# A change to a kernel

A Trainium2 kernel in raw Bass. Each change is traced through the code before it is run; then its result is given, and at the end why.

## The inputs

From the reference program:

~~~python
kernel_name = 'mk_gps_d2_gnn_r8_571f91'
~~~

The reference program's inputs, by name, type and shape:

~~~text
x: float32 [6250, 256]
src: int32 [206250]
dst: int32 [206250]
L0_gnn_Wq: float32 [256, 256]
L0_gnn_bq: float32 [256]
L0_gnn_Wk: float32 [256, 256]
L0_gnn_bk: float32 [256]
L0_gnn_Wv: float32 [256, 256]
L0_gnn_bv: float32 [256]
L0_gnn_Wo: float32 [256, 256]
L0_gnn_bo: float32 [256]
L0_mix_W_qkv: float32 [256, 768]
L0_mix_b_qkv: float32 [768]
L0_mix_W_out: float32 [256, 256]
L0_mix_b_out: float32 [256]
L0_ffn_W1: float32 [256, 1024]
L0_ffn_b1: float32 [1024]
L0_ffn_Wg: float32 [1024, 8]
L0_ffn_bg: float32 [8]
L0_ffn_Wd: float32 [8, 1024, 256]
L0_ffn_bd: float32 [8, 256]
L1_gnn_W_left: float32 [512, 256]
L1_gnn_b_left: float32 [256]
L1_gnn_W_right: float32 [256, 256]
L1_mix_Wq: float32 [256, 256]
L1_mix_bq: float32 [256]
L1_mix_Wk: float32 [256, 256]
L1_mix_bk: float32 [256]
L1_mix_Wv: float32 [256, 256]
L1_mix_bv: float32 [256]
L1_mix_Wfc: float32 [256, 256]
L1_mix_bfc: float32 [256]
L1_ffn_W_gat: float32 [256, 16]
L1_ffn_att_src: float32 [4, 4]
L1_ffn_att_dst: float32 [4, 4]
L1_ffn_b_gat: float32 [16]
L1_ffn_ln_gamma: float32 [16]
L1_ffn_ln_beta: float32 [16]
L1_ffn_W1: float32 [4, 256, 512]
L1_ffn_b1: float32 [4, 512]
L1_ffn_W2: float32 [4, 512, 256]
L1_ffn_b2: float32 [4, 256]
L1_ffn_edge_index: int32 [2, 131072]
~~~

## The kernel

This version passes the check below. Parts that the changes do not touch are left out, as marked.

~~~python
from contextlib import ExitStack
import numpy as np
import concourse.bass as bass
from concourse import mybir
ALU = mybir.AluOpType
ACT = mybir.ActivationFunctionType
F32 = mybir.dt.float32
BF16 = mybir.dt.bfloat16
I32 = mybir.dt.int32
AX = mybir.AxisListType
P = 128
N = 6250
C = 256
NT = 50
# ... lines 15 to 25 left out
def after_dma(eng, sem, t, per=1):
    wait_reg(eng, sem, (t + 1 + PRIME) * (16 * per))
def loaded(eng, sem, t, s, per=1, slots=2):
    wait_reg(eng, sem, (t - s) * (16 * per // slots) + 16 * per)
class Chain:
    def __init__(self, eng, sem, per):
        self.eng, self.sem, self.per = eng, sem, per
# ... lines 33 to 66 left out
def semaphores(nc, c, before="", after=""):
    held = []
    def sem(name):
        held.append(nc.alloc_semaphore(before + name + after))
        return held[-1]
# ... lines 72 to 80 left out
def row_of(ap):
    return ap.rearrange("(a n) -> a n", a=1)
def prime(sp, sems, dma_sems=()):
# ... lines 84 to 93 left out
        sem = semaphores(nc, c)
# ... lines 95 to 141 left out
BLK = 13
LA = 1612
NBA = LA // BLK
HEADS = 8
DK = C // HEADS
NSUP = 806
STEP = 2 * P
NSTEP = 856
SC = 7
NSP = SC * P
CS = 8
CT = 2 * CS
NCH = NSTEP // CS
TW = 3 * P + 1
D33 = DK + 1
VW = HEADS * D33
KW = C + VW
class LaneLists:
# ... lines 160 to 164 left out
        sb = lambda name, shape, dt=F32: c.enter_context(nc.sbuf_tensor("l_" + name, shape, dt))
# ... lines 166 to 173 left out
        self.same_done, self.kept = sem("l_same_done"), sem("l_kept")
# ... lines 175 to 182 left out
    def keep(self, sp):
        sp.wait_ge(self.in_done, 64)
        sp.wait_ge(self.same_done, 1)
        sp.dma_start(self.k.SRCL, self.k.srci[:]).then_inc(self.kept, 16)
        sp.dma_start(self.k.SAMEL, self.k.same[:]).then_inc(self.kept, 16)
        sp.wait_ge(self.kept, 32)
# ... lines 189 to 191 left out
    def dve_start(self, dve):
        k, dstf = self.k, self.dstf
        link = self.link = Chain(dve, self.dve_done, None)
# ... lines 195 to 202 left out
        dve.tensor_tensor(k.same[:, 1:LA], dstf[:, 1:LA], dstf[:, 0:LA - 1], ALU.is_equal).then_inc(self.same_done, 1)
# ... lines 204 to 225 left out
def project_nodes(nc, k, w):
    W3 = 6 * C
    with ExitStack() as c:
        sb = lambda name, shape, dt=F32: c.enter_context(nc.sbuf_tensor(name, shape, dt))
        sem = semaphores(nc, c)
# ... lines 231 to 268 left out
        q2_done, acc_done = sem("q2_done"), sem("acc_done")
# ... lines 270 to 273 left out
        tiles = [var_ready, rstd_ready, xn_done, xT_ps, xT_sb, proj_done, evac_done, mean_done, sq_done,
# ... lines 275 to 301 left out
        def _(sp):
# ... lines 303 to 307 left out
            for tile, src, o, n in [(braw, w["L0_gnn_bq"], 0, C), (braw, w["L0_gnn_bk"], C, C), (braw, w["L0_gnn_bv"], 2 * C, C),
                                    (bcat, w["L0_mix_b_qkv"], 3 * C, 3 * C)]:
                sp.dma_start(tile[:, o:o + n], src.partition_broadcast(P)).then_inc(w_in, 16)
# ... lines 311 to 339 left out
        def _(dve):
# ... lines 341 to 388 left out
            dve.tensor_copy(bcat[:, 0:3 * C].rearrange("p (g h d) -> p g h d", g=3, h=HEADS), by_head(braw[:])).then_inc(w_turned, 1)
# ... lines 390 to 398 left out
            dve.tensor_scalar(cn[:], cr[:], 1e-12, float(np.sqrt(N)), ALU.max, ALU.mult).then_inc(fin, 1)
# ... lines 400 to 406 left out
        def _(act):
            step = Chain(act, act_step, 2)
            def head(t, s):
                after(act, xT_ps, t)
                after(act, proj_done, t - 1)
                act.activation(xT[:], psT[:], ACT.Copy).then_inc(xT_sb, 1)
# ... lines 413 to 426 left out
        def _(pe):
# ... lines 428 to 442 left out
            def tail(t, s, fill):
# ... lines 444 to 451 left out
                last.then_inc(acc_done, 1)
# ... lines 453 to 464 left out
def rank_nodes(nc, k, cnt, nt, length, start, pos_i, inc_i, tag):
    with ExitStack() as c:
        sb = lambda name, shape, dt=F32: c.enter_context(nc.sbuf_tensor(name + tag, shape, dt))
        sem = semaphores(nc, c, after=tag)
# ... lines 469 to 473 left out
        psA = c.enter_context(nc.psum_tensor("psA" + tag, [P, 512], F32))
        psB = c.enter_context(nc.psum_tensor("psB" + tag, [P, 512], F32))
        summed, step = sem("summed"), sem("rank_step")
# ... lines 477 to 505 left out
def at(eng, sem, c, per, i):
    v = c * per + i + 1
    if not isinstance(v, int) or v > 0:
        wait_reg(eng, sem, v)
def plan_steps(nc, k, w):
    with ExitStack() as c:
        sb = lambda name, shape, dt=F32: c.enter_context(nc.sbuf_tensor("p_" + name, shape, dt))
        sem = semaphores(nc, c, before="p_")
# ... lines 514 to 521 left out
        a_i, bsc_i = sb("a_i", [P, SC], I32), sb("bsc_i", [P, SC], I32)
        bsr, first = sb("bsr", [1, NSP]), sb("first", [1, NSP])
        ls, ld = sb("ls", [P, SC, STEP], I32), sb("ld", [P, SC, STEP], I32)
        lsf, ldf, rel = (sb(x, [P, SC, STEP]) for x in ("lsf", "ldf", "rel"))
# ... lines 526 to 528 left out
        flg = sb("flg", [P, SC, 2, 4])
        turned = sb("turned", [P, NSP, 2])
        turned_i = sb("turned_i", [P, NSP, 2], I32)
        psA = c.enter_context(nc.psum_tensor("p_psA", [P, 512], F32))
# ... lines 533 to 540 stand in the diff
        TT = 2 * NSP
        def on_steps(ap):
            return ap.rearrange("(c p) -> p c", p=P)
        def on_tiles(ap):
            return ap.rearrange("(c p g) -> p c g", p=P, g=2)
        @block.sync
        def _(sp):
# ... lines 548 to 550 left out
            sp.dma_start(row_of(k.SRCP[EA:NSUP * STEP]), pad[:, 0, :]).then_inc(copied, 16)
            sp.dma_start(row_of(k.DSTP[EA:NSUP * STEP]), pad[:, 1, :]).then_inc(copied, 16)
            sp.dma_start(row_of(k.DLAST[0:1]), none[:]).then_inc(ends_out, 16)
            sp.dma_start(row_of(k.DFIRST[TT:TT + 1]), none[:]).then_inc(ends_out, 16)
            sp.wait_ge(b_done, 2)
            sp.dma_start(on_steps(k.STEPB), bsc[:], allow_slow_non_contiguous=True).then_inc(steps_out, 16)
            sp.dma_start(on_steps(k.STEPI), bsc_i[:], allow_slow_non_contiguous=True).then_inc(steps_out, 16)
            sp.wait_ge(steps_out, 32)
            sp.dma_start(bsr[:], row_of(k.STEPB)).then_inc(steps_in, 16)
            sp.dma_start(k.step_i[:], row_of(k.STEPI)).then_inc(steps_in, 16)
            sp.wait_ge(ends_done, 2)
            sp.dma_start(on_tiles(k.DFIRST[0:TT]), df[:], allow_slow_non_contiguous=True).then_inc(ends_out, 16)
            sp.dma_start(on_tiles(k.DLAST[1:TT + 1]), dz[:], allow_slow_non_contiguous=True).then_inc(ends_out, 16)
# ... lines 564 to 571 stand in the diff
            sp.wait_ge(flags_done, 1)
            sp.dma_start(k.FLG.rearrange("(c p g) f -> p c (g f)", p=P, g=2), flg[:].rearrange("p c g f -> p c (g f)")).then_inc(kept, 16)
# ... lines 574 to 580 stand in the diff
            pool.memset(pad[:, 1, :], N).then_inc(padded, 1)
            pool.memset(none[:], -7.0).then_inc(padded, 1)
            pool.iota(sidx_i[:], [[P, SC]], 0, 1).then_inc(padded, 1)
            pool.memset(T3[:, :, 0:1], -BIG).then_inc(padded, 1)
# ... lines 585 to 587 left out
            for lst, tab in ((ld, k.DSTP), (ls, k.SRCP)):
                for j in range(SC):
                    pool.indirect_dma_start(lst[:, j, :], None, tab.rearrange("(a b) -> a b", b=STEP),
                                            bass.IndirectOffsetOnAxis(ap=a_i[:, j:j + 1], axis=0)).then_inc(gathered, 16)
        @block.tensor
        def _(pe):
            pe.matmul(psA[:, 0:NT], k.ones[:], k.cnt[:], start=True, stop=True).then_inc(summed, 1)
            for r in range(2):
                pe.wait_ge(lists_done, 1 + 2 * r)
                if r:
                    pe.wait_ge(turn_sb, 1)
                for i in range(2 * SC):
                    table = rel if r == 0 else lsf
# ... lines 601 to 603 left out
        def _(dve):
# ... lines 605 to 624 left out
            link(dve.tensor_tensor(cmp[:], sidx[:].unsqueeze(2).to_broadcast([P, SC, NT]),
                                   TI[:].unsqueeze(1).to_broadcast([P, SC, NT]), ALU.is_ge))
            link(dve.tensor_reduce(bs[:], cmp[:], AX.X, ALU.add))
            link(dve.tensor_tensor(cmp[:], cmp[:], dl[:].unsqueeze(1).to_broadcast([P, SC, NT]), ALU.mult))
            link(dve.tensor_reduce(xs[:], cmp[:], AX.X, ALU.add))
            link(dve.tensor_tensor(a[:], sidx[:], xs[:], ALU.subtract))
            dve.tensor_scalar(a_i[:], a[:], float(NSUP - 1), None, ALU.min).then_inc(a_done, 1)
            dve.tensor_scalar(bsc[:], bs[:], float(NT - 1), None, ALU.min).then_inc(b_done, 1)
            dve.wait_ge(b_done, 1)
# ... lines 634 to 641 stand in the diff
            dve.tensor_copy(df[:].rearrange("p c g -> p (c g)"), d[:, :, 0]).then_inc(ends_done, 1)
            dve.tensor_copy(dz[:].rearrange("p c g -> p (c g)"), d[:, :, P - 1]).then_inc(ends_done, 1)
            for j in range(SC):
                last = dve.tensor_scalar(rel[:, j, :], ldf[:, j, :], b128[:, j:j + 1], None, ALU.subtract)
            last.then_inc(lists_done, 1)
            dve.wait_ge(lists_done, 1)
# ... lines 648 to 651 left out
            dve.tensor_scalar(T3[:, :, P + 1:TW], T3[:, :, P + 1:TW], -BIG, None, ALU.mult).then_inc(lists_done, 1)
            dve.tensor_copy(lsf[:], ls[:]).then_inc(lists_done, 1)
# ... lines 654 to 664 left out
            dve.tensor_scalar(flg[:, :, :, 3], both[:], -1.0, None, ALU.add).then_inc(flags_done, 1)
# ... lines 666 to 674 left out
def window_masks(nc, k):
    with ExitStack() as c:
        sb = lambda name, shape, dt=F32: c.enter_context(nc.sbuf_tensor("wm_" + name, shape, dt))
        sem = semaphores(nc, c, before="wm_")
# ... lines 679 to 681 left out
        made, step = sem("made"), sem("step")
        block = c.enter_context(nc.Block())
        @block.gpsimd
        def _(pool):
            pool.iota(col_i[:], [[1, P]], 0, 0).then_inc(made, 1)
            pool.iota(part_i[:], [[1, 1]], 0, 1).then_inc(made, 1)
        @block.vector
        def _(dve):
            link = Chain(dve, step, None)
            link.start_once()
            dve.wait_ge(made, 2)
            link(dve.tensor_scalar(low_i[:], part_i[:], HEADS - 1, None, ALU.bitwise_and))
            link(dve.tensor_scalar(part_i[:], part_i[:], 3, None, ALU.logical_shift_right))
            link(dve.tensor_scalar(col_i[:], col_i[:], HEADS - 1, None, ALU.bitwise_and))
            link(dve.tensor_copy(low[:], low_i[:]))
            link(dve.tensor_copy(high[:], part_i[:]))
            link(dve.tensor_copy(colh[:], col_i[:]))
            link(dve.tensor_scalar(k.selh[:], k.iota[:, 0:HEADS], low[:, 0:1], None, ALU.is_equal))
            link(dve.tensor_scalar(k.maskj[:], k.iota[:, 0:CT], high[:, 0:1], None, ALU.is_equal))
            link(dve.tensor_scalar(k.selT[:], colh[0:HEADS, :], k.part[0:HEADS, 0:1], None, ALU.is_equal))
# ... lines 702 to 708 stand in the diff
        kv = sb("kv", [P, 2, CT, KW])
        oht = sb("oht", [P, 2, CT * P])
        oh = k.hold[:, 0:2 * CT * P].rearrange("p (s t n) -> p s t n", s=2, t=CT)
        t3 = k.hold[:, 2 * CT * P:2 * CT * P + 2 * TW].rearrange("p (s f) -> p s f", s=2)
# ... lines 713 to 719 stand in the diff
        R, E = (sb(n, [P, P]) for n in ("R", "E"))
        rhs1 = sb("rhs1", [P, 2, CT])
        xs, ys, rhs2 = sb("xs", [HEADS, CT + 1]), sb("ys", [HEADS, CT + 1]), sb("rhs2", [HEADS, 2, CT])
        junk, inr = sb("junk", [P, 2, CT]), sb("inr", [P, 2])
        fd, fx, gm, ohrow = sb("fd", [HEADS, 1]), sb("fx", [HEADS, 1]), sb("gm", [HEADS, HEADS]), sb("ohrow", [HEADS, P])
        psQ = c.enter_context(nc.psum_tensor("e_psQ", [P, 2, 4, C], F32))
        psA = c.enter_context(nc.psum_tensor("e_psA", [P, 2, 512], F32))
        psX = c.enter_context(nc.psum_tensor("e_psX", [P, 512], F32))
# ... lines 728 to 742 stand in the diff
        def chunks(eng, body):
            body(0, 0)
            body(1, 1)
            with eng.Fori(1, (NCH - 3) // 2) as j:
# ... lines 747 to 749 left out
                body(i, i % 2)
        def first_of(i):
            return isinstance(i, int) and i == 0
        def last_of(i):
# ... lines 754 to 763 stand in the diff
            def ahead(i, s):
                at(sp, q_ps, i - 2, 4, 3)
                sp.dma_start(oht[:, s, :], k.REL.rearrange("s e -> (s e)")[bass.ds(i * CT * P, CT * P)].partition_broadcast(P))\
# ... lines 767 to 781 stand in the diff
            def body(i, s):
                if inside(i + 2):
                    ahead(i + 2, s)
                if inside(i + 1):
                    behind(i + 1, 1 - s)
# ... lines 787 to 792 stand in the diff
                loaded(pool, idx_in[s], i, s)
                for g in range(4):
                    at(pool, agg_ps, i - 2, CS, 2 * g + 1)
                    for t in range(4 * g, 4 * g + 4):
                        pool.indirect_dma_start(kv[:, s, t, :], None, k.KV,
                                                bass.IndirectOffsetOnAxis(ap=idx[:, s, t:t + 1], axis=0)).then_inc(kv_in[s][g], 16)
# ... lines 799 to 833 stand in the diff
                                     acc[:, bass.ds(b[t // 2 % 4] + 1, 1), 0:C].rearrange("p a n -> p (a n)"), start=True, stop=True)
                last.then_inc(q_ps, 1)
            def turn_scores(i):
# ... lines 837 to 851 stand in the diff
                if g % 2 == 0:
                    b = windows(mybir.EngineType.PE, 2 * g, 4)
                expand(0, 0, g, b)
            turn_scores(0)
            b = windows(mybir.EngineType.PE, CS, 4)
            expand(1, 1, 0, b)
            expand(1, 1, 1, b)
            def body(i, s):
                more = inside(i + 1)
# ... lines 861 to 877 stand in the diff
                at(pe, pv_done, i - 1, 4, 3)
                pe.transpose(psP[:, 0:P], E[:], k.ident[:]).then_inc(p_ps, 1)
                if inside(i + 2):
                    b = windows(mybir.EngineType.PE, i * CS + 2 * CS, 4)
                    expand(i + 2, s, 0, b)
# ... lines 883 to 896 stand in the diff
            dve.memset(xs[:], -BIG).then_inc(set_done, 1)
            dve.memset(ys[:], -BIG).then_inc(set_done, 1)
            dve.wait_ge(set_done, 2)
            link = Chain(dve, x_step, LINKS)
            def score(i, s, g):
                tiles = slice(4 * g, 4 * g + 4)
                loaded(dve, kv_in[s][g], i, s, per=4)
                at(dve, q_ps, i, 4, g)
                dve.tensor_tensor(kv[:, s, tiles, 0:C], psQ[:, g % 2], kv[:, s, tiles, 0:C], ALU.mult).then_inc(mul_done, 1)
                at(dve, mul_done, i, 4, g)
                dve.tensor_reduce(S[:, tiles, :], kv[:, s, tiles, 0:C].rearrange("p t (h d) -> p t h d", h=HEADS), AX.X, ALU.add)\
                    .then_inc(s_done, 1)
            def scans(i, s):
# ... lines 910 to 913 left out
                dve.tensor_tensor(rhs1[:], k.maskj[:].unsqueeze(1).to_broadcast([P, 2, CT]),
                                  FL[:, P - 1:P + 1].unsqueeze(2).to_broadcast([P, 2, CT]), ALU.mult).then_inc(x1_done, 1)
            def carries(i, s):
# ... lines 917 to 921 left out
                dve.tensor_tensor(rhs2[:, 1, :], ys[:, 1:CT + 1], flg[:, s, 1:CT + 1, 0], ALU.add).then_inc(x2_done, 1)
# ... lines 923 to 939 left out
            def weigh(i, s, g):
                tiles = slice(4 * g, 4 * g + 4)
                v = kv[:, s, tiles, C:KW].rearrange("p t (h d) -> p t h d", h=HEADS)
                if g == 0:
                    at(dve, p_ps, i, 1, 0)
                p = psP[:, 4 * g * HEADS:(4 * g + 4) * HEADS].rearrange("p (t h) -> p t h", h=HEADS)\
                    .unsqueeze(3).to_broadcast([P, 4, HEADS, D33])
                dve.tensor_tensor(v, p, v, ALU.mult).then_inc(pv_done, 1)
            def correct(i, b):
                at(dve, fac_ps, i, 1, 0)
# ... lines 950 to 991 stand in the diff
                weigh(i, s, 0)
                correct(i, b)
# ... lines 994 to 1007 stand in the diff
    with ExitStack() as c:
        sb = lambda name, shape, dt=F32: c.enter_context(nc.sbuf_tensor(name + tag, shape, dt))
        sem = semaphores(nc, c, after=tag)
# ... lines 1011 to 1017 left out
        ends_in, step, exp_done, spread, turned, joined, stored, pool_set = (sem("j_" + n) for n in (
# ... lines 1019 to 1023 left out
        def _(sp):
            sp.dma_start(ends[:], table.rearrange("(p i) f -> p i f", i=length)[:, length - 1, :]).then_inc(ends_in, 16)
# ... lines 1026 to 1037 left out
        def _(dve):
            link = Chain(dve, step, None)
            link.start_once()
            dve.tensor_scalar(diag[:], k.ident[:], last_node, None, ALU.mult).then_inc(diag_done, 1)
# ... lines 1042 to 1046 left out
            for h in range(heads):
                if H:
                    m = D1 * H + h
                    dve.tensor_scalar(diag[:], k.ident[:], ends[:, m:m + 1], None, ALU.mult).then_inc(diag_done, 1)
# ... lines 1051 to 1055 left out
                    dve.wait_ge(exp_done, h + 1)
# ... lines 1057 to 1067 left out
        def _(act):
            if H:
                for h in range(H):
                    act.wait_ge(x_done, h + 1)
                    act.activation(X[:], X[:], ACT.Exp, scale=scale).then_inc(exp_done, 1)
        @block.tensor
        def _(pe):
            pe.wait_ge(diag_done, 1)
            pe.matmul(ps[:, 0:P], k.ones[:], diag[:], start=True, stop=True).then_inc(spread, 1)
            for h in range(heads):
                if H:
                    pe.wait_ge(diag_done, h + 2)
                    pe.matmul(ps[:, 0:P], k.ones[:], diag[:], start=True, stop=True).then_inc(spread, 1)
                pe.wait_ge(wm_done, h + 1)
                pe.transpose(psW[:, 0:P], X[:], k.ident[:]).then_inc(turned, 1)
# ... lines 1083 to 1088 left out
TG = EG // P
HG = 64
LG = EG // P + HG
HE = 4
SB = 8
class GatCount:
# ... lines 1095 to 1098 left out
        sb = lambda name, shape, dt=F32: c.enter_context(nc.sbuf_tensor("c_" + name, shape, dt))
# ... lines 1100 to 1127 left out
    def dve_start(self, dve):
        k, nat, nat_i, tmp_i = self.k, self.nat, self.nat_i, self.tmp_i
        link = self.link = Chain(dve, self.setup, None)
        link.start_once()
        dve.wait_ge(self.nat_in, 32)
        dve.tensor_scalar(nat[:, 0, :], nat_i[:, 0, :], float(N - 1), None, ALU.min).then_inc(self.nat_done, 1)
# ... lines 1134 to 1153 left out
def attention_output(nc, k, w):
    with ExitStack() as c:
        sb = lambda name, shape, dt=F32: c.enter_context(nc.sbuf_tensor("b_" + name, shape, dt))
        sem = semaphores(nc, c, before="b_")
        wo, wout = sb("wo", [P, KC, C]), sb("wout", [P, KC, C])
        bias, bias2 = sb("bias", [P, C]), sb("bias2", [P, C])
# ... lines 1160 to 1169 left out
        step, z_done, att_done, ps_T, sb_T, ps_O, xb_done, out_done = (sem(n) for n in (
            "step", "z_done", "att_done", "ps_T", "sb_T", "ps_O", "xb_done", "out_done"))
        count = GatCount(nc, k, w, c, sem)
# ... lines 1173 to 1175 left out
        def _(sp):
# ... lines 1177 to 1180 left out
            sp.dma_start(bias[:], w["L0_mix_b_out"].partition_broadcast(P)).then_inc(w_in, 16)
            sp.dma_start(bias2[:], w["L0_gnn_bo"].partition_broadcast(P)).then_inc(w_in, 16)
# ... lines 1183 to 1194 left out
        def _(dve):
            link = Chain(dve, step, None)
            link.start_once()
            def attend(t, s):
# ... lines 1199 to 1201 left out
                dve.tensor_tensor(att[:, s, :].rearrange("p (d h) -> p h d", h=HEADS), v, r, ALU.mult).then_inc(att_done, 1)
            def finish(t, s, first=False):
# ... lines 1204 to 1207 left out
                dve.tensor_tensor(xo[:, s, :], xt[:, s, :], bias[:], ALU.add).then_inc(xb_done, 1)
# ... lines 1209 to 1233 left out
        def _(act):
            def body(t, s):
                after(act, ps_T, t)
                after(act, ps_O, t - 2)
                act.activation(aT[:, s], psT[:, 0:6], ACT.Copy).then_inc(sb_T, 1)
# ... lines 1239 to 1267 left out
        sb = lambda name, shape, dt=F32: c.enter_context(nc.sbuf_tensor("o_" + name, shape, dt))
# ... lines 1269 to 1271 left out
        self.oht = sb("oht", [P, 2, SB, P])
# ... lines 1273 to 1316 left out
        link = Chain(dve, self.setup, None)
# ... lines 1318 to 1411 left out
GT = 5
# ... lines 1413 to 1417 left out
def routed_ffn(nc, k, w, second, x_in_dram, x_out_dram):
    EX = 4 if second else 8
# ... lines 1420 to 1422 left out
    with ExitStack() as c:
        sb = lambda name, shape, dt=F32: c.enter_context(nc.sbuf_tensor(name + tag, shape, dt))
        sem = semaphores(nc, c, after=tag)
# ... lines 1426 to 1436 left out
        if not second:
            wg, bg = sb("wg", [P, MH, EX]), sb("bg", [P, EX])
            L, X8, oh, cand = (sb(n, [P, GT, EX]) for n in ("L", "X8", "oh", "cand"))
# ... lines 1440 to 1534 left out
        def _(dve):
# ... lines 1536 to 1580 left out
            def body(g, s, more):
# ... lines 1582 to 1586 left out
                for i in range(GT):
                    acc = xg[:, s, i, :]
# ... lines 1589 to 1616 left out
        def _(act):
            act.wait_ge(w_in, 16 * (16 if second else 20))
            def body(g, s, more):
# ... lines 1620 to 1625 left out
                for m in range(MH):
                    if sort and m in breaks:
                        sort.act_step(act, *slot(g, breaks.index(m)))
                    for h in range(2):
                        after_step(act, hp_done, g, HS, 2 * m + h)
                        act.activation(H[:, m, h * HALF:(h + 1) * HALF], psH[:, h, 0:HALF], ACT.Gelu,
                                       bias=b1[:, m:m + 1]).then_inc(h_done, 1)
# ... lines 1633 to 1694 left out
def normed_nodes(nc, k, w):
    CA = C + 1
    with ExitStack() as c:
        sb = lambda name, shape, dt=F32: c.enter_context(nc.sbuf_tensor("n_" + name, shape, dt))
        sem = semaphores(nc, c, before="n_")
# ... lines 1700 to 1706 left out
        set_done, var_ready, rstd_ready, xn_done, xm_done, acc_done, stored, ln_step, fin = (sem(n) for n in (
# ... lines 1708 to 1778 left out
def fold_second_layer(nc, k, w):
    CA = C + 1
    with ExitStack() as c:
        sb = lambda name, shape, dt=F32: c.enter_context(nc.sbuf_tensor("g_" + name, shape, dt))
        sem = semaphores(nc, c, before="g_")
# ... lines 1784 to 1799 left out
        w_in, iota_done, step, turned, turned_sb, mm, mm_sb = (sem(n) for n in (
# ... lines 1801 to 1893 left out
SLE = 4
def edge_sums(nc, k):
    with ExitStack() as c:
        sb = lambda name, shape, dt=F32: c.enter_context(nc.sbuf_tensor("s_" + name, shape, dt))
        sem = semaphores(nc, c, before="s_")
        idx = sb("idx", [P, SLE, BLK], I32)
# ... lines 1900 to 1902 left out
        idx_in = [sem(f"idx_in{s}") for s in range(SLE)]
        x_in = [sem(f"x_in{s}") for s in range(SLE)]
        stored = [sem(f"stored{s}") for s in range(SLE)]
        step, sums_done, set_done, carried = sem("step"), sem("sums_done"), sem("set_done"), sem("carried")
# ... lines 1907 to 1964 left out
def second_layer_nodes(nc, k, w):
    with ExitStack() as c:
        sb = lambda name, shape, dt=F32: c.enter_context(nc.sbuf_tensor("m_" + name, shape, dt))
        sem = semaphores(nc, c, before="m_")
        idx = sb("idx", [P, 2, 2], I32)
# ... lines 1970 to 1987 left out
        stored_x, stored_g, ln_step, step = sem("stored_x"), sem("stored_g"), sem("ln_step"), sem("step")
# ... lines 1989 to 2007 left out
        def _(pool):
            def gather(t, s):
                after(pool, idx_done, t)
                after(pool, hn_done, t - 2)
                for i, tab in enumerate((k.PS, k.INS)):
                    pool.indirect_dma_start(r[:, s, i, :], None, tab,
                                            bass.IndirectOffsetOnAxis(ap=idx[:, s, i:i + 1], axis=0)).then_inc(r_in[s], 16)
# ... lines 2015 to 2019 left out
        def _(dve):
# ... lines 2021 to 2026 left out
            def index(t, s):
# ... lines 2028 to 2030 left out
                dve.tensor_copy(idx[:, s, 1:2], k.inc_i[:, bass.ds(t, 1)]).then_inc(idx_done, 1)
            def body(t, s):
# ... lines 2033 to 2037 left out
                dve.tensor_scalar(hn[:], rsum[:], rc[:, bass.ds(t, 1)], None, ALU.mult).then_inc(hn_done, 1)
# ... lines 2039 to 2066 left out
        def _(act):
            def body(t, s):
                after(act, ps_T, t)
                after(act, ps_O, t - 1)
                act.activation(hT[:], psT[:], ACT.Copy).then_inc(sb_T, 1)
                after(act, ps_U, t)
                after(act, ps_G, t - 1)
                act.activation(yT[:], psU[:], ACT.Copy).then_inc(sb_U, 1)
# ... lines 2075 to 2103 left out
def gat_edges(nc, k):
    GB = 16
    R = 24
    with ExitStack() as c:
        sb = lambda name, shape, dt=F32: c.enter_context(nc.sbuf_tensor("t_" + name, shape, dt))
        sem = semaphores(nc, c, before="t_")
# ... lines 2110 to 2113 left out
        same, bias = sb("same", [P, LG]), sb("bias", [P, LG])
        gn = sb("gn", [P, NT, R])
        gr = sb("gr", [P, 2, GB, R])
        idx = sb("idx", [P, 2, GB], I32)
        first_f, first_i, g0 = sb("first_f", [P, 1]), sb("first_i", [P, 1], I32), sb("g0", [P, R])
        sd_in, gn_in, zeroed, zero_st, placed, z_in, first_done, g0_in, moved, idx_done, step, e_done, x_done, p_done, stored = (
            sem(n) for n in ("sd_in", "gn_in", "zeroed", "zero_st", "placed", "z_in", "first_done", "g0_in", "moved",
# ... lines 2121 to 2126 left out
        def _(sp):
# ... lines 2128 to 2130 left out
            sp.wait_ge(zeroed, 1)
# ... lines 2132 to 2139 left out
        def _(pool):
            pool.memset(z[:], 0.0).then_inc(zeroed, 1)
# ... lines 2142 to 2146 left out
            pool.wait_ge(first_done, 1)
            pool.indirect_dma_start(g0[:], None, k.G, bass.IndirectOffsetOnAxis(ap=first_i[:], axis=0)).then_inc(g0_in, 16)
            def gather(b, s):
                after(pool, idx_done, b)
                after(pool, moved, b - 2)
                for j in range(GB):
                    pool.indirect_dma_start(gr[:, s, j, :], None, k.G,
                                            bass.IndirectOffsetOnAxis(ap=idx[:, s, j:j + 1], axis=0)).then_inc(g_in[s], 16)
            ring(pool, gather, n=nb)
        @block.vector
        def _(dve):
# ... lines 2158 to 2167 left out
            dve.tensor_copy(first_i[:], first_f[:]).then_inc(first_done, 1)
            def index(b, s):
                dve.tensor_copy(idx[:, s, :], sd[:, bass.ds(b * GB, GB), 0]).then_inc(idx_done, 1)
            def move(b, s):
                loaded(dve, g_in[s], b, s, per=GB)
                dve.tensor_copy(g[:, bass.ds(b * GB, GB), :], gr[:, s]).then_inc(moved, 1)
# ... lines 2174 to 2215 left out
def gat_gates(nc, k, w):
    R = 24
    with ExitStack() as c:
        sb = lambda name, shape, dt=F32: c.enter_context(nc.sbuf_tensor("h_" + name, shape, dt))
        sem = semaphores(nc, c, before="h_")
# ... lines 2221 to 2231 left out
        v_in, r_in, step, d_done, d_exp, var_done, rstd_done, x_done, x_exp = (sem(n) for n in (
# ... lines 2233 to 2235 left out
        def _(sp):
            for i, n in enumerate(("L1_ffn_b_gat", "L1_ffn_ln_gamma", "L1_ffn_ln_beta")):
                sp.dma_start(vec[:, i, :], w[n].partition_broadcast(P)).then_inc(v_in, 16)
# ... lines 2239 to 2310 left out
def program(nc, w, out, scratch):
    k = Core()
    with ExitStack() as c:
        sb = lambda name, shape, dt=F32: c.enter_context(nc.sbuf_tensor(name, shape, dt))
        k.ident, k.ones = sb("ident", [P, P]), sb("ones", [P, P])
# ... lines 2316 to 2327 left out
        k.STEPB, k.STEPI, k.FIRST = scratch("STEPB", [NSP]), scratch("STEPI", [NSP], I32), scratch("FIRST", [NSP])
        k.DLAST, k.DFIRST = scratch("DLAST", [2 * NSP + 1]), scratch("DFIRST", [2 * NSP + 1])
        k.SRCL, k.SAMEL = scratch("SRCL", [P, LA], I32), scratch("SAMEL", [P, LA])
        k.first, k.last = sb("first", [P, 1]), sb("last", [P, 1])
# ... lines 2332 to 2343 left out
        k.SD, k.ZD = scratch("SD", [P * LG, 2], I32), scratch("ZD", [P * LG, HE])
        k.PG, k.ING = scratch("PG", [P * LG, 24]), scratch("ING", [P + 1, 24])
        constants(nc, k, w["x"])
        with ExitStack() as ca:
            lane = lambda name, dt: ca.enter_context(nc.sbuf_tensor(name, [P, LA], dt))
            k.srci, k.dsti, k.same = lane("srci", I32), lane("dsti", I32), lane("same", F32)
            project_nodes(nc, k, w)
            rank_nodes(nc, k, k.cnt[:], NT, LA, k.start[:], k.pos_i[:], k.inc_i[:], "_a")
        with ExitStack() as cg:
            k.hold = cg.enter_context(nc.sbuf_tensor("hold", [P, 5 * TG], F32))
# ... lines 2354 to 2362 stand in the diff
                    window_masks(nc, k)
                    edge_attention(nc, k, w)
                attention_output(nc, k, w)
            rank_nodes(nc, k, k.cnt2[:], HG, LG, k.start2[:], k.pos2_i[:], k.inc2_i[:], "_g")
            routed_ffn(nc, k, w, False, k.X1, k.X2)
        with ExitStack() as ca:
            lane = lambda name, dt: ca.enter_context(nc.sbuf_tensor(name, [P, LA], dt))
            k.srci, k.same = lane("srci2", I32), lane("same2", F32)
# ... lines 2371 to 2397 left out
~~~

## The check

Each version is built for the chip and then run in the instruction-level simulator with its race detector on. The run must end, and the outputs must be finite and agree with the reference within bounds. A version can fail by a data race, a semaphore race, a deadlock, NaN or inf, wrong values, a read of memory that it has not written, or a refusal by the build. The simulator fills memory that was never written with NaN and refuses most reads of bytes that still belong to an earlier tile. The race detector takes semaphore waits and drains, with what follows from them, as order. Queue order serves between TensorE's matmuls and transposes, except in the row-tile case below; on another engine it does not order a compute instruction's write after an earlier compute instruction's read, whatever the distance. It also counts as data races, when nothing orders them, two engines on one PSUM bank and 32-partition quadrant, reads included; two matmuls from different row tiles of one tiling mode into one bank and quadrant; and two Pool instructions in which different Q7 cores both read or both write the same 16 partitions, the cores being counted from each operand's start partition. A wait on an engine's compute instruction covers its earlier compute instructions. Most reads of SBUF or PSUM bytes last written under another tensor's name are refused, padding included.

## Change 1, to the kernel above

~~~diff
--- before.py
+++ after.py
@@ -533,8 +533,8 @@
         psS = c.enter_context(nc.psum_tensor("p_psS", [P, 4, 4, P], F32))
         padded, copied, summed, step, a_done, b_done = (sem(x) for x in (
             "padded", "copied", "summed", "step", "a_done", "b_done"))
-        gathered, steps_out, steps_in, first_done, lists_done, ends_done = (sem(x) for x in (
-            "gathered", "steps_out", "steps_in", "first_done", "lists_done", "ends_done"))
+        gathered, steps_out, steps_in, lists_done, ends_done = (sem(x) for x in (
+            "gathered", "steps_out", "steps_in", "lists_done", "ends_done"))
         ends_out, ends_in, flags_done, turn_ps, turn_sb, kept = (sem(x) for x in (
             "ends_out", "ends_in", "flags_done", "turn_ps", "turn_sb", "kept"))
         block = c.enter_context(nc.Block())
@@ -564,8 +564,6 @@
             sp.wait_ge(ends_out, 64)
             sp.dma_start(pl[:], on_tiles(k.DLAST[0:TT]), allow_slow_non_contiguous=True).then_inc(ends_in, 16)
             sp.dma_start(nf[:], on_tiles(k.DFIRST[1:TT + 1]), allow_slow_non_contiguous=True).then_inc(ends_in, 16)
-            sp.wait_ge(first_done, 2)
-            sp.dma_start(row_of(k.FIRST), first[:]).then_inc(kept, 16)
             sp.wait_ge(lists_done, 2)
             sp.dma_start(k.REL.rearrange("(c p) e -> p c e", p=P), rel[:]).then_inc(kept, 16)
             sp.dma_start(k.T3D.rearrange("(c p g) f -> p c (g f)", p=P, g=2), T3[:].rearrange("p (c g) f -> p c (g f)", g=2)).then_inc(kept, 16)
@@ -574,7 +572,7 @@
             sp.wait_ge(turn_sb, 2)
             sp.dma_start(k.SRCI, turned_i[:].rearrange("p s g -> p (s g)")).then_inc(kept, 16)
             sp.dma_start(k.RELT, turned[:].rearrange("p s g -> p (s g)")).then_inc(kept, 16)
-            sp.wait_ge(kept, 16 * 6)
+            sp.wait_ge(kept, 16 * 5)
         @block.gpsimd
         def _(pool):
             pool.memset(pad[:, 0, :], 0).then_inc(padded, 1)
@@ -634,8 +632,10 @@
             dve.tensor_copy(bsc_i[:], bsc[:]).then_inc(b_done, 1)
             link(dve.tensor_scalar(b128[:], bs[:], float(P), None, ALU.mult))
             dve.wait_ge(steps_in, 32)
-            dve.memset(first[:, 0:1], 0.0).then_inc(first_done, 1)
-            dve.tensor_tensor(first[:, 1:NSP], bsr[:, 1:NSP], bsr[:, 0:NSP - 1], ALU.is_equal).then_inc(first_done, 1)
+            dve.memset(first[:, 0:1], 0.0)
+            link(dve.tensor_tensor(first[:, 1:NSP], bsr[:, 1:NSP], bsr[:, 0:NSP - 1], ALU.is_equal))
+            link(dve.scalar_tensor_tensor(out=first[:], in0=bsr[:], scalar=float(-NT - 1), in1=first[:], op0=ALU.add, op1=ALU.mult))
+            link(dve.tensor_scalar(k.step_r[:], first[:], float(NT + 1), None, ALU.add))
             dve.wait_ge(gathered, 16 * 2 * SC)
             link(dve.tensor_copy(ldf[:], ld[:]))
             d = ldf[:].rearrange("p c (g e) -> p (c g) e", e=P)
@@ -702,7 +702,7 @@
             link(dve.tensor_scalar(k.negpart[:], k.part[:], -1.0, None, ALU.mult))
 def edge_attention(nc, k, w):
     scale = float(DK) ** -0.5
-    LINKS = 11
+    LINKS = 10
     with ExitStack() as c:
         sb = lambda name, shape, dt=F32: c.enter_context(nc.sbuf_tensor("e_" + name, shape, dt))
         sem = semaphores(nc, c, before="e_")
@@ -713,7 +713,6 @@
         flg = sb("flg", [HEADS, 2, CT + 1, 4])
         idx = sb("idx", [P, 2, CT], I32)
         relt = sb("relt", [P, 2, CT])
-        first = sb("first", [P, 2, CS])
         S = sb("S", [P, CT, HEADS])
         FL = sb("FL", [P, 2 * P])
         F, L = FL[:, 0:P], FL[:, P:2 * P]
@@ -728,15 +727,15 @@
         psP = c.enter_context(nc.psum_tensor("e_psP", [P, 512], F32))
         ST, M1, M2, FAC = psX[:, 0:P], psX[0:HEADS, P:P + 2 * CT], psX[:, 2 * P:2 * P + 2 * CT], psX[:, 3 * P:3 * P + HEADS]
         set_done, table_in, q_in, zeroed = sem("set_done"), sem("table_in"), sem("q_in"), sem("zeroed")
-        rel_in, t3_in, flg_in, idx_in, relt_in, first_in = ([sem(f"{n}_in{s}") for s in range(2)] for n in (
-            "rel", "t3", "flg", "idx", "relt", "first"))
+        rel_in, t3_in, flg_in, idx_in, relt_in = ([sem(f"{n}_in{s}") for s in range(2)] for n in (
+            "rel", "t3", "flg", "idx", "relt"))
         kv_in = [[sem(f"kv_in{s}_{g}") for g in range(4)] for s in range(2)]
         q_ps, st_ps, m1_ps, m2_ps, p_ps, fac_ps, agg_ps = (sem(n) for n in (
             "q_ps", "st_ps", "m1_ps", "m2_ps", "p_ps", "fac_ps", "agg_ps"))
         mul_done, s_done, x1_done, x2_done, x3_done, g_done, pv_done, acc_done = (sem(n) for n in (
             "mul_done", "s_done", "x1_done", "x2_done", "x3_done", "g_done", "pv_done", "acc_done"))
-        exp_done, oht_done, oh_done, oht_abs, oh_abs = (sem(n) for n in (
-            "exp_done", "oht_done", "oh_done", "oht_abs", "oh_abs"))
+        exp_done, oht_done, oh_done, oht_abs, oh_abs, fac_done = (sem(n) for n in (
+            "exp_done", "oht_done", "oh_done", "oht_abs", "oh_abs", "fac_done"))
         x_step = sem("x_step")
         block = c.enter_context(nc.Block())
         acc = k.QA
@@ -754,10 +753,10 @@
             return isinstance(i, int) and i == NCH - 1
         def inside(i):
             return not isinstance(i, int) or i < NCH
-        def windows(engine, first, n):
+        def windows(engine, first, n, table=k.step_i):
             return nc.values_load_multi_w_load_instructions(
-                k.step_i[0:1, bass.ds(first, n)], engines=[engine], min_val=0, max_val=NT - 1,
-                skip_runtime_bounds_check_because="the table holds the window of each step, made as min(count, NT - 1)")[1]
+                table[0:1, bass.ds(first, n)], engines=[engine], min_val=0, max_val=NT + 1 if table is k.step_r else NT - 1,
+                skip_runtime_bounds_check_because="the tables hold the window of each step, min(count, NT - 1), or NT + 1")[1]
         @block.sync
         def _(sp):
             sp.dma_start(acc[:, 1:NT + 1, 0:C], k.Q.rearrange("(t p) c -> p t c", p=P)).then_inc(q_in, 16)
@@ -767,15 +766,13 @@
                     .then_inc(rel_in[s], 16)
                 at(sp, s_done, i - 2, 4, 3)
                 sp.dma_start(idx[:, s, :], k.SRCI[:, bass.ds(i * CT, CT)]).then_inc(idx_in[s], 16)
-                at(sp, oh_done, i - 2, 1, 0)
+                at(sp, oh_done, i - 2, 2, 1)
                 sp.dma_start(relt[:, s, :], k.RELT[:, bass.ds(i * CT, CT)]).then_inc(relt_in[s], 16)
             def behind(i, s):
                 at(sp, x3_done, i - 2, 1, 0)
                 sp.dma_start(t3[:, s, :], k.T3D[bass.ds(i * CT, CT), :].unsqueeze(1).to_broadcast([CT, HEADS, TW])).then_inc(t3_in[s], 16)
                 sp.dma_start(flg[:, s].rearrange("p t f -> p (t f)"),
                              k.FLG.rearrange("t f -> (t f)")[bass.ds(i * CT * 4, (CT + 1) * 4)].partition_broadcast(HEADS)).then_inc(flg_in[s], 16)
-                at(sp, acc_done, i - 2, CS, CS - 1)
-                sp.dma_start(first[:, s, :], k.FIRST[bass.ds(i * CS, CS)].partition_broadcast(P)).then_inc(first_in[s], 16)
             ahead(0, 0)
             ahead(1, 1)
             behind(0, 0)
@@ -787,7 +784,7 @@
             chunks(sp, body)
         @block.gpsimd
         def _(pool):
-            pool.memset(acc[:, 0, :], 0.0).then_inc(zeroed, 1)
+            pool.memset(acc[:, NT + 1, :], 0.0).then_inc(zeroed, 1)
             pool.memset(acc[:, 1:NT + 1, C:VW], 0.0).then_inc(zeroed, 1)
             def gather(i, s):
                 loaded(pool, idx_in[s], i, s)
@@ -799,35 +796,85 @@
             chunks(pool, gather)
         @block.scalar
         def _(act):
-            def mask_nodes(i, s):
-                loaded(act, rel_in[s], i, s)
-                act.activation(oht[:, s, :], oht[:, s, :], ACT.Abs, bias=k.negpart[:, 0:1]).then_inc(oht_abs, 1)
-                at(act, oht_abs, i, 1, 0)
-                act.activation(oht[:, s, :], oht[:, s, :], ACT.Relu, bias=k.ones[:, 0:1], scale=-1.0).then_inc(oht_done, 1)
-            def mask_edges(i, s):
-                loaded(act, relt_in[s], i, s)
-                at(act, agg_ps, i - 2, CS, CS - 1)
-                for t in range(CT):
+            HT = CT * P // 2
+            def far_nodes(i, s, h):
+                if h == 0:
+                    loaded(act, rel_in[s], i, s)
+                o = oht[:, s, h * HT:(h + 1) * HT]
+                act.activation(o, o, ACT.Abs, bias=k.negpart[:, 0:1]).then_inc(oht_abs, 1)
+            def mask_nodes(i, s, h):
+                at(act, oht_abs, i, 2, h)
+                o = oht[:, s, h * HT:(h + 1) * HT]
+                act.activation(o, o, ACT.Relu, bias=k.ones[:, 0:1], scale=-1.0).then_inc(oht_done, 1)
+            def far_edges(i, s, tiles):
+                if tiles[0] == 0:
+                    loaded(act, relt_in[s], i, s)
+                    at(act, agg_ps, i - 2, CS, CS - 1)
+                for t in tiles:
                     last = act.activation(oh[:, s, t, :], k.iota[:], ACT.Abs, bias=relt[:, s, t:t + 1])
-                last.then_inc(oh_abs, 1)
-                at(act, oh_abs, i, 1, 0)
-                act.activation(oh[:, s], oh[:, s], ACT.Relu, bias=k.ones[:, 0:1], scale=-1.0).then_inc(oh_done, 1)
-            mask_nodes(0, 0)
-            mask_edges(0, 0)
-            mask_nodes(1, 1)
+                if tiles[-1] % (CT // 2) == CT // 2 - 1:
+                    last.then_inc(oh_abs, 1)
+            def mask_edges(i, s, h):
+                at(act, oh_abs, i, 2, h)
+                o = oh[:, s, h * CS:(h + 1) * CS]
+                act.activation(o, o, ACT.Relu, bias=k.ones[:, 0:1], scale=-1.0).then_inc(oh_done, 1)
+            def keep(i, u, b):
+                at(act, agg_ps, i, CS, u)
+                act.activation(acc[:, bass.ds(b[u], 1), :].rearrange("p a n -> p (a n)"), psA[:, u % 2, 0:VW], ACT.Copy)\
+                    .then_inc(acc_done, 1)
+            for i in range(2):
+                for h in range(2):
+                    far_nodes(i, i, h)
+                for h in range(2):
+                    mask_nodes(i, i, h)
+                if i == 0:
+                    far_edges(0, 0, range(CT))
+                    for h in range(2):
+                        mask_edges(0, 0, h)
             def body(i, s):
-                if inside(i + 2):
-                    mask_nodes(i + 2, s)
+                more, most, old = inside(i + 1), inside(i + 2), not first_of(i)
+                if old:
+                    b = windows(mybir.EngineType.Activation, i * CS - CS, CS + 4)
+                    before, b = b[0:CS], b[CS:]
+                else:
+                    b = windows(mybir.EngineType.Activation, 0, 4)
+                for h in range(2):
+                    if old:
+                        keep(i - 1, 2 + h, before)
+                    if most:
+                        far_nodes(i + 2, s, h)
+                for h in range(2):
+                    if old:
+                        keep(i - 1, 4 + h, before)
+                    if most:
+                        mask_nodes(i + 2, s, h)
+                if more:
+                    far_edges(i + 1, 1 - s, range(0, 3))
+                for h in range(2):
+                    if old:
+                        keep(i - 1, 6 + h, before)
+                    if more:
+                        far_edges(i + 1, 1 - s, range(3 + 2 * h, 5 + 2 * h))
                 at(act, x3_done, i, 1, 0)
                 act.activation(E[:], R[:], ACT.Exp, scale=scale)
                 act.activation(fx[:], fd[:], ACT.Exp, scale=scale).then_inc(exp_done, 1)
-                if inside(i + 1):
-                    mask_edges(i + 1, 1 - s)
+                if more:
+                    far_edges(i + 1, 1 - s, range(7, 8))
+                    far_edges(i + 1, 1 - s, range(8, CT))
+                for h in range(2):
+                    keep(i, h, b)
+                    if more:
+                        mask_edges(i + 1, 1 - s, h)
+                if last_of(i):
+                    b = windows(mybir.EngineType.Activation, i * CS, CS)
+                    for u in range(2, CS):
+                        keep(i, u, b)
+                    at(act, acc_done, i, CS, CS - 1)
             chunks(act, body)
         @block.tensor
         def _(pe):
             def expand(i, s, g, b):
-                at(pe, oht_done, i, 1, 0)
+                at(pe, oht_done, i, 2, g // 2)
                 at(pe, mul_done, i, 4, g - 2)
                 for t in range(4 * g, 4 * g + 4):
                     last = pe.matmul(psQ[:, g % 2, t % 4, :], oht[:, s, t * P:(t + 1) * P],
@@ -837,15 +884,19 @@
                 at(pe, s_done, i, 4, 3)
                 at(pe, x3_done, i - 1, 1, 0)
                 pe.transpose(ST, S[:].rearrange("p t h -> p (t h)"), k.ident[:]).then_inc(st_ps, 1)
-            def sums(i, s, g):
+            def sums(i, s, g, r):
                 at(pe, pv_done, i, 4, g)
-                if g == 0:
-                    at(pe, oh_done, i, 1, 0)
+                if g % 2 == 0:
+                    at(pe, oh_done, i, 2, g // 2)
                 for u in (2 * g, 2 * g + 1):
                     at(pe, acc_done, i, CS, u - 2)
                     pe.matmul(psA[:, u % 2, 0:VW], oh[:, s, 2 * u, :], kv[:, s, 2 * u, C:KW], start=True, stop=False)
-                    pe.matmul(psA[:, u % 2, 0:VW], oh[:, s, 2 * u + 1, :], kv[:, s, 2 * u + 1, C:KW], start=False, stop=True)\
-                        .then_inc(agg_ps, 1)
+                    pe.matmul(psA[:, u % 2, 0:VW], oh[:, s, 2 * u + 1, :], kv[:, s, 2 * u + 1, C:KW], start=False, stop=False)
+                    at(pe, acc_done, i, CS, u - 1)
+                    if u == 0:
+                        at(pe, fac_done, i, 1, 0)
+                    pe.matmul(psA[:, u % 2, 0:VW], k.ident[:], acc[:, bass.ds(r[u % 4], 1), :].rearrange("p a n -> p (a n)"),
+                              start=False, stop=True).then_inc(agg_ps, 1)
             pe.wait_ge(q_in, 16)
             pe.wait_ge(zeroed, 2)
             for g in range(4):
@@ -861,17 +912,18 @@
                 if more:
                     b = windows(mybir.EngineType.PE, i * CS + CS + 4, 4)
                 if not first_of(i):
-                    sums(i - 1, 1 - s, 1)
+                    sums(i - 1, 1 - s, 1, windows(mybir.EngineType.PE, i * CS - CS, 4, k.step_r))
                 at(pe, x1_done, i, 1, 0)
                 pe.matmul(M1, k.selh[:], rhs1[:].rearrange("p a t -> p (a t)"), start=True, stop=True).then_inc(m1_ps, 1)
                 if not first_of(i):
-                    sums(i - 1, 1 - s, 2)
+                    r = windows(mybir.EngineType.PE, i * CS - CS + 4, 4, k.step_r)
+                    sums(i - 1, 1 - s, 2, r)
                 if more:
                     expand(i + 1, 1 - s, 2, b)
                 at(pe, x2_done, i, 1, 0)
                 pe.matmul(M2, k.selT[:], rhs2[:].rearrange("p a t -> p (a t)"), start=True, stop=True).then_inc(m2_ps, 1)
                 if not first_of(i):
-                    sums(i - 1, 1 - s, 3)
+                    sums(i - 1, 1 - s, 3, r)
                 if more:
                     expand(i + 1, 1 - s, 3, b)
                 at(pe, exp_done, i, 1, 0)
@@ -883,14 +935,14 @@
                 at(pe, g_done, i, 1, 0)
                 pe.matmul(FAC, k.ones[0:1, :], k.ones[0:1, 0:HEADS], start=True, stop=False)
                 pe.matmul(FAC, ohrow[:], gm[:], start=False, stop=True).then_inc(fac_ps, 1)
-                sums(i, s, 0)
+                sums(i, s, 0, windows(mybir.EngineType.PE, i * CS, 4, k.step_r))
                 if more:
                     turn_scores(i + 1)
                 if inside(i + 2):
                     expand(i + 2, s, 1, b)
                 if last_of(i):
                     for g in range(1, 4):
-                        sums(i, s, g)
+                        sums(i, s, g, windows(mybir.EngineType.PE, i * CS + g // 2 * 4, 4, k.step_r))
             chunks(pe, body)
         @block.vector
         def _(dve):
@@ -950,42 +1002,24 @@
                 if not isinstance(i, int) or i:
                     at(dve, acc_done, i - 1, CS, CS - 1)
                 row = acc[:, bass.ds(b[0], 1), :].rearrange("p a (h d) -> p (a h) d", h=HEADS)
-                link(dve.tensor_tensor(row, row, FAC.unsqueeze(2).to_broadcast([P, HEADS, D33]), ALU.mult))
-            def add(i, s, g, b):
-                if g == 0:
-                    loaded(dve, first_in[s], i, s)
-                for u in (2 * g, 2 * g + 1):
-                    row = acc[:, bass.ds(b[u], 1), :].rearrange("p a n -> p (a n)")
-                    at(dve, agg_ps, i, CS, u)
-                    at(dve, acc_done, i, CS, u - 1)
-                    dve.scalar_tensor_tensor(out=row, in0=row, scalar=first[:, s, u:u + 1], in1=psA[:, u % 2, 0:VW],
-                                             op0=ALU.mult, op1=ALU.add).then_inc(acc_done, 1)
+                dve.tensor_tensor(row, row, FAC.unsqueeze(2).to_broadcast([P, HEADS, D33]), ALU.mult).then_inc(fac_done, 1)
             for g in range(4):
                 score(0, 0, g)
             def body(i, s):
                 link.start(i)
                 more, old = inside(i + 1), not first_of(i)
-                if old:
-                    b = windows(mybir.EngineType.DVE, i * CS - CS, 2 * CS)
-                    before, b = b[0:CS], b[CS:]
-                else:
-                    b = windows(mybir.EngineType.DVE, 0, CS)
+                b = windows(mybir.EngineType.DVE, i * CS, 1)
                 if old:
                     weigh(i - 1, 1 - s, 2)
                 scans(i, s)
-                if old:
-                    add(i - 1, 1 - s, 1, before)
                 if more:
                     score(i + 1, 1 - s, 0)
                 carries(i, s)
                 if old:
                     weigh(i - 1, 1 - s, 3)
-                    add(i - 1, 1 - s, 2, before)
                 if more:
                     score(i + 1, 1 - s, 1)
                 maxima(i, s)
-                if old:
-                    add(i - 1, 1 - s, 3, before)
                 if more:
                     score(i + 1, 1 - s, 2)
                 rescale(i)
@@ -994,14 +1028,10 @@
                 weigh(i, s, 1)
                 if more:
                     score(i + 1, 1 - s, 3)
-                add(i, s, 0, b)
                 link.end()
                 if last_of(i):
-                    for g in range(1, 4):
-                        if g > 1:
-                            weigh(i, s, g)
-                        add(i, s, g, b)
-                    at(dve, acc_done, i, CS, CS - 1)
+                    weigh(i, s, 2)
+                    weigh(i, s, 3)
             chunks(dve, body)
 def join_lanes(nc, k, table, length, last_node, first_node, H, D1, scale, incoming, tag):
     W = (D1 + 1) * H if H else D1
@@ -2354,9 +2384,9 @@
             k.lo, k.hi, k.dcol = (k.hold[:, i * TG:(i + 1) * TG] for i in range(3))
             k.pair = k.hold[:, 3 * TG:5 * TG].bitcast(I32).rearrange("p (t i) -> p t i", i=2)
             with ExitStack() as ce:
-                k.QA = ce.enter_context(nc.sbuf_tensor("QA", [P, NT + 1, VW], F32))
+                k.QA = ce.enter_context(nc.sbuf_tensor("QA", [P, NT + 2, VW], F32))
                 with ExitStack() as cw:
-                    k.step_i = cw.enter_context(nc.sbuf_tensor("step_i", [1, NSP], I32))
+                    k.step_i, k.step_r = (cw.enter_context(nc.sbuf_tensor(n, [1, NSP], I32)) for n in ("step_i", "step_r"))
                     k.selh, k.maskj, k.selT, k.negpart = (cw.enter_context(nc.sbuf_tensor(n, s, F32)) for n, s in (
                         ("selh", [P, HEADS]), ("maskj", [P, CT]), ("selT", [HEADS, P]), ("negpart", [P, 1])))
                     plan_steps(nc, k, w)
~~~

### Trace

1. The hunks, in order.
 - plan_steps: semaphore `first_done` goes; the FIRST store and its wait go; the `kept` total drops from 6 to 5 stores.
 - plan_steps DVE: `first` becomes a linked chain that ends in `k.step_r`, [1, NSP] I32.
 - edge_attention: LINKS 11 to 10; SBUF `first` and `first_in` go; `fac_done` is new; `windows` takes a table.
 - sync: `oh_done` is counted 2 per chunk; the FIRST load goes.
 - Pool: zeroes row NT+1 of `acc` instead of row 0.
 - ScalarE: masks are split in halves; `keep` copies psA to `acc` and increments `acc_done`.
 - TensorE: `sums` adds a third matmul, identity times an `acc` row.
 - DVE: `add` goes; `correct` increments `fac_done`.
 - program: QA gets NT+2 rows; `step_r` is allocated.

2. The `kept` count. Remaining stores: REL, T3D, FLG, SRCI, RELT. That is five, and 16 * 5 matches.

3. `step_r` values. `bsr` holds STEPB, min(count, 49); STEPI is its integer copy. `first` is 1 where the window equals the previous one. Then (bsr - 51) * first + 51 gives bsr where same and 51 where new. Row 51 = NT+1 is the zeroed row. But `step_i` holds bs = a count of tiles with TI <= s, capped at 49, and the passing code indexes `b[...] + 1` in `expand` yet `b[0]` in `correct` and `b[u]` in the old `add`. So node window w sits at Q in row w+1, while its accumulator is written at row w: row w has had its Q used already. For w = 0 the accumulator row is 0.

4. Does the chain in plan_steps order itself? `dve.memset(first[:, 0:1], 0.0)` carries no increment; the next tensor_tensor writes `first[:, 1:NSP]`, disjoint, and is linked. A wait on an engine's compute instruction covers its earlier compute instructions, so the wait inside `link` (Chain, partly left out, used throughout as issue, increment and wait) covers the memset. The third op reads and writes `first` in place, same elements. The fourth writes I32 from fp32; 51 and small integers are exact. `step_r` is read later by engine register loads in another function's block, after this block's end; `step_i` gets there by DMA whose `steps_in` is waited on. The Block's end orders `step_r` just as it must order DVE-written `b128`-like results such as `k.selh`, read by later blocks.
 The chain's count: start_once and per=None, so extra links are not counted against a constant.

5. Are the operands legal? scalar_tensor_tensor with immediate scalar, both inputs partition 0. ACT.Copy from PSUM to SBUF is used elsewhere. TensorE moving operand `acc` row: VW = 8 * 33 = 264 fp32, under 512, the psA slot is one 2 KiB bank. An identity matmul of fp32 yields the row; the group is start, continue, stop into the same columns. Between the second and third matmul another group could open in that bank? u's bank is u % 2; the next u uses the other. Fine.

6. LINKS. Removed: the link in `correct`. Eleven minus one gives ten. `add` used no link.

7. `acc_done` counts: eight increments per chunk, from `keep` in order u = 0..7. Body(i) runs keep(i-1, 2..7), then keep(i, 0..1). In the last body, keep(i, 2..7) follows. Sequence for chunk 0: 0,1 in body 0; 2..7 in body 1. Good. `b` lists: `windows(i*CS-CS, CS+4)` gives `before` = 8 and b = 4, b[0], b[1] used. Good. `windows` starts at i*8-8 in the table of 896: last end 856-8+4, in bounds.

8. TensorE indices `r[u % 4]`: g=1 uses u = 2,3 from base i*CS-CS: right. g=2 has base +4, u = 4,5 to r[0], r[1]; g=3 uses r[2], r[3]. g=0 base i*CS. At the tail: g=1 base +0; g=2,3 base +4. Right. `windows` with max 51 for `step_r`; slice row 51 is in NT+2 = 52 rows.

9. Does the row read hold good data? For step u with same window, the row was written by keep(u-1); `at(pe, acc_done, i, CS, u - 1)` waits for it. For u = 0 that is value i*8, so keep(i-1, 7). Then `fac_done` i+1: correct(i) scaled row b[0]. If step 0 opens a new window, PE reads row 51 and `correct` scales row b[0], which holds... For a new window w, row w holds Q of window w-1 (or row 0: nothing).

10. Row 0 is thus the question: does anything now write row 0 before `correct(0)` reads it? The old code memset `acc[:, 0, :]`; the new one memsets `acc[:, NT+1, :]` and `acc[:, 1:NT+1, C:VW]`; the DMA fills `acc[:, 1:NT+1, 0:C]`. `b[0]` for chunk 0 is step_i[0].

11. Work out step_i[0]. `cmp = sidx >= TI`, reduced over NT tiles to bs, capped at 49. 
 If TI is the inclusive end of each tile's steps, bs[0] = 0 whenever tile 0 has at least one step. The table's meaning, "min(count, NT - 1)", and min_val 0 agree with a window number from 0; with `b128 = bs * 128` subtracted from destination nodes to get `rel`, window 0 is nodes 0..127. Destination nodes of a 200k-edge graph start in window 0, so step_i[0] = 0. Hence row 0 is b[0] in chunk 0.

12. Does `correct(0)` run then? Body 0 calls `correct(i, b)` unconditionally on the printed lines: `if not isinstance(i, int) or i:` guards only the acc_done wait, and the multiply follows for i = 0. It reads `row = acc[:, 0, :]` in full: 264 columns never written under the name QA. The new-window path reads row 51 on TensorE, so the result might not enter the sum, yet the read occurs. Could an early return stand among the left-out lines? The kernel above prints `at(dve, fac_ps, i, 1, 0)`, then line 950 `if not isinstance...`, with no line omitted: `correct` starts at 948, `at` at 949, 950 next. The call: `weigh(i, s, 0)`, `correct(i, b)` printed at consecutive lines 991 to 993, unguarded by indentation.

13. Would another block write row 0 of QA first? QA is allocated right before plan_steps, which handles p_ names; window_masks writes wm_ and k masks. No printed line writes `k.QA` before edge_attention, and the block there holds only q_in DMA rows 1..50 and two memsets. `keep(0, 0)` writes row 0 later: it waits on agg_ps, whose third matmul waits `fac_done`, so after `correct(0)`.

14. Other races, briefly. `expand` reads row b+1 while keep writes row b: the window w+1 row becomes an accumulator only once window w+1 opens, by steps after; expand for a step of window w reads row w+1, and row w+1 is written by keep at a step of w+1, later than its expansion chain. `correct(i+1)` waits acc_done of i. When a chunk opens a new window, `correct` scales row w, the old Q of w-1, whose expansions preceded. The psA banks: keep and matmul alternate under agg_ps and acc_done u-2. Halved masks: `oht_done` and `oh_done` two per chunk, consumers use g // 2. far_edges sets (0-2, 3-4, 5-6, 7, 8-15) cover all 16, increments at t = 7 and 15.

15. Forecast: the first fault met is the first `correct`, a VectorE read of QA row 0 that nothing wrote, since the zero fill moved from row 0 to row NT + 1. It could be reported either as an unwritten read or as a read of bytes last written under another tensor's name; row 0 is subsequently overwritten by `keep`. The read itself is the earliest event. The remaining doubt is whether step_i[0] is 0, with TI's construction left out.

Verdict before the run: it reads memory that it has not written, or goes out of bounds (chance of passing: 12 in 100).

### Result

The version deadlocked.

~~~text
DeadlockException: Deadlock detected!
simulate(): machine quiescent with 12 timeline(s) still parked — deadlock:
  Core 0: ACT waits for an instruction of its own.
  The program has branches, so an instruction said to be still to come may never run.
  Core 0: ACT is stuck at I-2375 (Activation, kernel.py:820): e_oh_abs (Sem141) is 1 and must be >= 2. ACT I-2410 (Activation, kernel.py:814) would add 1, but comes 19 instructions after this wait, on the same engine; 11 more instructions would add to it.
  Core 0: PE is stuck at I-3438 (EventSemaphore, just before kernel.py:880): e_oht_done (Sem138) is 2 and must be >= 3. ACT I-2380 (Activation, kernel.py:808) would add 1, but comes 3 instructions after I-2375, where ACT is stuck; 11 more instructions would add to it.
  Core 0: SP is stuck at I-1819 (DMACopy, kernel.py:770): e_oh_done (Sem139
~~~

## Trying a fix

ACT stands at the second prologue `mask_edges`: `oh_abs` is 1, it needs 2. `far_edges(0, 0, range(CT))` tests only `tiles[-1]`, 15, so it increments once. PE and SP (its line is cut) wait behind ACT. Halves must be signalled separately, as the body's ranges do.
A second circular wait lies in body 1. `far_edges(i + 1, ...)` waits for `agg_ps` step 7 of chunk i - 1, whose third matmul waits for `keep(i - 1, 6)`, issued later on ACT. Tiles 0 to 2 replace only tiles of steps 0 and 1, so `tiles[-1] // 2` suffices; later ranges follow `keep` waits.
Steps 10 to 13 hold as well: `correct(0)` reads unwritten row 0. Pool must zero it again, counted in `zeroed`.

~~~diff
--- before.py
+++ after.py
@@ -785,4 +785,5 @@
         @block.gpsimd
         def _(pool):
+            pool.memset(acc[:, 0, :], 0.0).then_inc(zeroed, 1)
             pool.memset(acc[:, NT + 1, :], 0.0).then_inc(zeroed, 1)
             pool.memset(acc[:, 1:NT + 1, C:VW], 0.0).then_inc(zeroed, 1)
@@ -810,5 +811,5 @@
                 if tiles[0] == 0:
                     loaded(act, relt_in[s], i, s)
-                    at(act, agg_ps, i - 2, CS, CS - 1)
+                    at(act, agg_ps, i - 2, CS, tiles[-1] // 2)
                 for t in tiles:
                     last = act.activation(oh[:, s, t, :], k.iota[:], ACT.Abs, bias=relt[:, s, t:t + 1])
@@ -829,5 +830,6 @@
                     mask_nodes(i, i, h)
                 if i == 0:
-                    far_edges(0, 0, range(CT))
+                    for h in range(2):
+                        far_edges(0, 0, range(h * CS, (h + 1) * CS))
                     for h in range(2):
                         mask_edges(0, 0, h)
@@ -899,5 +901,5 @@
                               start=False, stop=True).then_inc(agg_ps, 1)
             pe.wait_ge(q_in, 16)
-            pe.wait_ge(zeroed, 2)
+            pe.wait_ge(zeroed, 3)
             for g in range(4):
                 if g % 2 == 0:
~~~

Chunk 0 now gives `oh_abs` two increments, and ACT reaches `keep(i - 1, 6)` before anything needs step 7. Tiles 3 to 6 follow `keep` 6 and 7, and tiles 7 to 15 follow `keep` 7, so no mask still being read is overwritten. Row 0 reaches `correct(0)` through TensorE's wait and `fac_ps`. The remaining risk is a race in the new `keep` and `correct` order, or a left-out link count that does not match `LINKS`. Chance of passing: 82 in 100.

The patched version passed the check.

The run confirms that both circular waits are gone. The messages showed only the first; the second was read from the printed code. The patched version was not run on a chip. No run tested the hunks alone. That `correct(0)` meets row 0 rests on `step_i[0]` being 0, which needs the left-out making of `TI`; the try states it outright. The patch cures the fault, adds beyond that only the Pool fill of row 0 with its count in `zeroed`, and keeps the halves and the `keep` order. No further printed place needs mending.

## Why change 1 failed

The rule comes from the code: an engine that waits for its own later instruction never gets there. Before the change `mask_edges` made one increment per chunk and waited for one, and the sums were added to `acc` on VectorE. ScalarE's wait for the last step of chunk i - 2 therefore depended on no later ScalarE instruction. The move to `keep` ended that protection. The split into halves made the fault that the messages report: two waits for chunk 0, but one increment from the prologue's single `far_edges` call.

A chip would hang too: the Trainium skill (TensorE page) calls the ScalarE queue strict FIFO, so the later increment cannot pass the wait.

The trace in hindsight. Step 14 fell short: "far_edges sets (0-2, 3-4, 5-6, 7, 8-15) cover all 16, increments at t = 7 and 15". That holds for the calls in `body`, but it leaves out the prologue's. Setting that call's increments against `at(act, oh_abs, i, 2, h)` for h = 0 and 1 would have shown the shortage.

The step also never tested `at(act, agg_ps, i - 2, CS, CS - 1)` against the position of `keep(i - 1, 6 + h, before)`, which comes after `range(0, 3)`.

Steps 10 to 13 named another fault, the unwritten row 0 of `acc`. It is likely real, depending on `step_i[0]` being 0, but no run showed it. It could not come first: TensorE parks at chunk 1's `expand`, before `fac_ps`, which `correct` awaits. The patched version lacks it. Step 15's forecast that this would be the first fault met is therefore false.

To carry over. When a change splits one counted semaphore step into halves, count the increments of each call, the prologue's included, against every wait. When copies move onto an engine that also builds masks, check that no wait there depends on a copy issued later on the same engine.
